# First version of the DLRM tower: table lookups, three pairwise-interaction layers and a three-layer MLP, in raw Bass with hand-placed semaphores

A Trainium2 kernel in raw Bass, reviewed for correctness before it was run.

## The reference

~~~python
import numpy as np
import jax
import jax.numpy as jnp
def _softmax(x, axis=-1):
    return jax.nn.softmax(x, axis=axis)
def _gelu(x):
    return jax.nn.gelu(x, approximate=True)
def _silu(x):
    return jax.nn.silu(x)
def _sigmoid(x):
    return jax.nn.sigmoid(x)
def _layernorm(x, axis=-1, eps=1e-05):
    m = jnp.mean(x, axis=axis, keepdims=True)
    v = jnp.var(x, axis=axis, keepdims=True)
    return (x - m) / jnp.sqrt(v + eps)
def _scatter_add(tgt, idx, src, axis=0):
    return tgt.at[idx].add(src)
def _segment_sum(src, seg, n):
    return jax.ops.segment_sum(src, seg, n)
kernel_name = 'mk_dlrm_tower_d1_rec_r8_5b49fd'
def setup_inputs(seed: int=0):
    np.random.seed(seed)
    _w = jnp.asarray
    def _rec_inputs():
        import jax
        import jax.numpy as jnp
        _tk = jax.random.key(seed)
        dense_ctx = jax.random.normal(jax.random.fold_in(_tk, 190), (512, 16), jnp.float32)
        ids = jnp.stack([jax.random.randint(jax.random.fold_in(_tk, 200 + f), (512,), 0, v, jnp.int32) for f, v in enumerate([12500, 125000, 1000, 12500, 125000, 1250, 12500, 1250, 12500, 125000, 1250, 1000, 1000, 1000, 12500, 1000, 1250, 1250, 12500, 1250, 12500, 1000, 1250, 1250, 12500, 1000, 1000, 1000, 1250, 1000, 1000, 1000])], axis=1)
        tbl_0 = 0.05 * jax.random.normal(jax.random.fold_in(_tk, 500 + 0), (12500, 64), jnp.float32)
        tbl_1 = 0.05 * jax.random.normal(jax.random.fold_in(_tk, 500 + 1), (125000, 64), jnp.float32)
        tbl_2 = 0.05 * jax.random.normal(jax.random.fold_in(_tk, 500 + 2), (1000, 64), jnp.float32)
        tbl_3 = 0.05 * jax.random.normal(jax.random.fold_in(_tk, 500 + 3), (12500, 64), jnp.float32)
        tbl_4 = 0.05 * jax.random.normal(jax.random.fold_in(_tk, 500 + 4), (125000, 64), jnp.float32)
        tbl_5 = 0.05 * jax.random.normal(jax.random.fold_in(_tk, 500 + 5), (1250, 64), jnp.float32)
        tbl_6 = 0.05 * jax.random.normal(jax.random.fold_in(_tk, 500 + 6), (12500, 64), jnp.float32)
        tbl_7 = 0.05 * jax.random.normal(jax.random.fold_in(_tk, 500 + 7), (1250, 64), jnp.float32)
        tbl_8 = 0.05 * jax.random.normal(jax.random.fold_in(_tk, 500 + 8), (12500, 64), jnp.float32)
        tbl_9 = 0.05 * jax.random.normal(jax.random.fold_in(_tk, 500 + 9), (125000, 64), jnp.float32)
        tbl_10 = 0.05 * jax.random.normal(jax.random.fold_in(_tk, 500 + 10), (1250, 64), jnp.float32)
        tbl_11 = 0.05 * jax.random.normal(jax.random.fold_in(_tk, 500 + 11), (1000, 64), jnp.float32)
        tbl_12 = 0.05 * jax.random.normal(jax.random.fold_in(_tk, 500 + 12), (1000, 64), jnp.float32)
        tbl_13 = 0.05 * jax.random.normal(jax.random.fold_in(_tk, 500 + 13), (1000, 64), jnp.float32)
        tbl_14 = 0.05 * jax.random.normal(jax.random.fold_in(_tk, 500 + 14), (12500, 64), jnp.float32)
        tbl_15 = 0.05 * jax.random.normal(jax.random.fold_in(_tk, 500 + 15), (1000, 64), jnp.float32)
        tbl_16 = 0.05 * jax.random.normal(jax.random.fold_in(_tk, 500 + 16), (1250, 64), jnp.float32)
        tbl_17 = 0.05 * jax.random.normal(jax.random.fold_in(_tk, 500 + 17), (1250, 64), jnp.float32)
        tbl_18 = 0.05 * jax.random.normal(jax.random.fold_in(_tk, 500 + 18), (12500, 64), jnp.float32)
        tbl_19 = 0.05 * jax.random.normal(jax.random.fold_in(_tk, 500 + 19), (1250, 64), jnp.float32)
        tbl_20 = 0.05 * jax.random.normal(jax.random.fold_in(_tk, 500 + 20), (12500, 64), jnp.float32)
        tbl_21 = 0.05 * jax.random.normal(jax.random.fold_in(_tk, 500 + 21), (1000, 64), jnp.float32)
        tbl_22 = 0.05 * jax.random.normal(jax.random.fold_in(_tk, 500 + 22), (1250, 64), jnp.float32)
        tbl_23 = 0.05 * jax.random.normal(jax.random.fold_in(_tk, 500 + 23), (1250, 64), jnp.float32)
        tbl_24 = 0.05 * jax.random.normal(jax.random.fold_in(_tk, 500 + 24), (12500, 64), jnp.float32)
        tbl_25 = 0.05 * jax.random.normal(jax.random.fold_in(_tk, 500 + 25), (1000, 64), jnp.float32)
        tbl_26 = 0.05 * jax.random.normal(jax.random.fold_in(_tk, 500 + 26), (1000, 64), jnp.float32)
        tbl_27 = 0.05 * jax.random.normal(jax.random.fold_in(_tk, 500 + 27), (1000, 64), jnp.float32)
        tbl_28 = 0.05 * jax.random.normal(jax.random.fold_in(_tk, 500 + 28), (1250, 64), jnp.float32)
        tbl_29 = 0.05 * jax.random.normal(jax.random.fold_in(_tk, 500 + 29), (1000, 64), jnp.float32)
        tbl_30 = 0.05 * jax.random.normal(jax.random.fold_in(_tk, 500 + 30), (1000, 64), jnp.float32)
        tbl_31 = 0.05 * jax.random.normal(jax.random.fold_in(_tk, 500 + 31), (1000, 64), jnp.float32)
        _rk = jax.random.fold_in(_tk, 7)
        W_top1 = 0.0606339 * jax.random.normal(jax.random.fold_in(_tk, 801), (272, 512), jnp.float32)
        W_top2 = 0.0441942 * jax.random.normal(jax.random.fold_in(_tk, 802), (512, 256), jnp.float32)
        W_top3 = 0.0625 * jax.random.normal(jax.random.fold_in(_tk, 803), (256, 1), jnp.float32)
        b_top1 = jnp.zeros((512,), jnp.float32)
        b_top2 = jnp.zeros((256,), jnp.float32)
        return (dense_ctx, ids, tbl_0, tbl_1, tbl_2, tbl_3, tbl_4, tbl_5, tbl_6, tbl_7, tbl_8, tbl_9, tbl_10, tbl_11, tbl_12, tbl_13, tbl_14, tbl_15, tbl_16, tbl_17, tbl_18, tbl_19, tbl_20, tbl_21, tbl_22, tbl_23, tbl_24, tbl_25, tbl_26, tbl_27, tbl_28, tbl_29, tbl_30, tbl_31, W_top1, b_top1, W_top2, b_top2, W_top3)
    dense_ctx, ids, tbl_0, tbl_1, tbl_2, tbl_3, tbl_4, tbl_5, tbl_6, tbl_7, tbl_8, tbl_9, tbl_10, tbl_11, tbl_12, tbl_13, tbl_14, tbl_15, tbl_16, tbl_17, tbl_18, tbl_19, tbl_20, tbl_21, tbl_22, tbl_23, tbl_24, tbl_25, tbl_26, tbl_27, tbl_28, tbl_29, tbl_30, tbl_31, W_top1, b_top1, W_top2, b_top2, W_top3 = _rec_inputs()
    def _L0_rec_setup():
        import jax, jax.numpy as jnp
        import numpy as np
        B, NF, EMB = (256, 32, 64)
        FEAT_MAP_DIM = [128, 128, 128]
        key = jax.random.key(seed)
        ks = jax.random.split(key, 7)
        inp = jax.random.normal(ks[0], (B, NF, EMB), dtype=jnp.float32)
        in_chs = [NF * NF, FEAT_MAP_DIM[0] // 2 * NF, FEAT_MAP_DIM[1] // 2 * NF]
        params = {}
        for i, (ic, oc) in enumerate(zip(in_chs, FEAT_MAP_DIM)):
            bound = 1.0 / np.sqrt(ic)
            params[f'W{i}'] = jax.random.uniform(ks[1 + 2 * i], (oc, ic), jnp.float32, -bound, bound)
            params[f'b{i}'] = jax.random.uniform(ks[2 + 2 * i], (oc,), jnp.float32, -bound, bound)
        return {'inp': inp, **params}
    _L0_rec_all = _L0_rec_setup()
    _L0_rec_in = {k: v for k, v in _L0_rec_all.items() if k in ('W0', 'b0', 'W1', 'b1', 'W2', 'b2')}
    del _L0_rec_all
    return {'dense_ctx': dense_ctx, 'ids': ids, 'tbl_0': tbl_0, 'tbl_1': tbl_1, 'tbl_2': tbl_2, 'tbl_3': tbl_3, 'tbl_4': tbl_4, 'tbl_5': tbl_5, 'tbl_6': tbl_6, 'tbl_7': tbl_7, 'tbl_8': tbl_8, 'tbl_9': tbl_9, 'tbl_10': tbl_10, 'tbl_11': tbl_11, 'tbl_12': tbl_12, 'tbl_13': tbl_13, 'tbl_14': tbl_14, 'tbl_15': tbl_15, 'tbl_16': tbl_16, 'tbl_17': tbl_17, 'tbl_18': tbl_18, 'tbl_19': tbl_19, 'tbl_20': tbl_20, 'tbl_21': tbl_21, 'tbl_22': tbl_22, 'tbl_23': tbl_23, 'tbl_24': tbl_24, 'tbl_25': tbl_25, 'tbl_26': tbl_26, 'tbl_27': tbl_27, 'tbl_28': tbl_28, 'tbl_29': tbl_29, 'tbl_30': tbl_30, 'tbl_31': tbl_31, 'W_top1': W_top1, 'b_top1': b_top1, 'W_top2': W_top2, 'b_top2': b_top2, 'W_top3': W_top3, 'L0_rec_W0': _L0_rec_in['W0'], 'L0_rec_b0': _L0_rec_in['b0'], 'L0_rec_W1': _L0_rec_in['W1'], 'L0_rec_b1': _L0_rec_in['b1'], 'L0_rec_W2': _L0_rec_in['W2'], 'L0_rec_b2': _L0_rec_in['b2']}
def reference(dense_ctx, ids, tbl_0, tbl_1, tbl_2, tbl_3, tbl_4, tbl_5, tbl_6, tbl_7, tbl_8, tbl_9, tbl_10, tbl_11, tbl_12, tbl_13, tbl_14, tbl_15, tbl_16, tbl_17, tbl_18, tbl_19, tbl_20, tbl_21, tbl_22, tbl_23, tbl_24, tbl_25, tbl_26, tbl_27, tbl_28, tbl_29, tbl_30, tbl_31, W_top1, b_top1, W_top2, b_top2, W_top3, L0_rec_W0, L0_rec_b0, L0_rec_W1, L0_rec_b1, L0_rec_W2, L0_rec_b2):
    import jax
    import jax.numpy as jnp
    def _L0_rec_ref(inp, W0, b0, W1, b1, W2, b2):
        import jax, jax.numpy as jnp
        import numpy as np
        B, NF, EMB = (256, 32, 64)
        FEAT_MAP_DIM = [128, 128, 128]
        nf = inp.shape[1]
        Ws, bs = ([W0, W1, W2], [b0, b1, b2])
        h = inp
        outs = []
        n_layers = len(Ws)
        for i, (W, b) in enumerate(zip(Ws, bs)):
            O, Hj = (W.shape[0], h.shape[1])
            Wr = W.reshape(O, Hj, nf)
            nxt = jnp.einsum('bjk,bzk,ojz->bok', h, inp, Wr) + b[None, :, None]
            if i != n_layers - 1:
                h, o = (nxt[:, :O // 2], nxt[:, O // 2:])
            else:
                o = nxt
            outs.append(o)
        out = jnp.concatenate(outs, axis=1)
        return jnp.sum(out, axis=2)
    e = jnp.stack([tbl_0[ids[:, 0]], tbl_1[ids[:, 1]], tbl_2[ids[:, 2]], tbl_3[ids[:, 3]], tbl_4[ids[:, 4]], tbl_5[ids[:, 5]], tbl_6[ids[:, 6]], tbl_7[ids[:, 7]], tbl_8[ids[:, 8]], tbl_9[ids[:, 9]], tbl_10[ids[:, 10]], tbl_11[ids[:, 11]], tbl_12[ids[:, 12]], tbl_13[ids[:, 13]], tbl_14[ids[:, 14]], tbl_15[ids[:, 15]], tbl_16[ids[:, 16]], tbl_17[ids[:, 17]], tbl_18[ids[:, 18]], tbl_19[ids[:, 19]], tbl_20[ids[:, 20]], tbl_21[ids[:, 21]], tbl_22[ids[:, 22]], tbl_23[ids[:, 23]], tbl_24[ids[:, 24]], tbl_25[ids[:, 25]], tbl_26[ids[:, 26]], tbl_27[ids[:, 27]], tbl_28[ids[:, 28]], tbl_29[ids[:, 29]], tbl_30[ids[:, 30]], tbl_31[ids[:, 31]]], axis=1)
    z = _L0_rec_ref(e, L0_rec_W0, L0_rec_b0, L0_rec_W1, L0_rec_b1, L0_rec_W2, L0_rec_b2)
    z = z.reshape(z.shape[0], -1)
    h = jnp.concatenate([z, dense_ctx], axis=1)
    h = jnp.maximum(h @ W_top1 + b_top1, 0.0)
    h = jnp.maximum(h @ W_top2 + b_top2, 0.0)
    y = h @ W_top3
    return y
_drawn_inputs = setup_inputs
def setup_inputs(seed=0):
    import zlib
    import numpy as np
    out = dict(_drawn_inputs(seed))
    spreads = {'b_top1': (0.0, 0.509), 'b_top2': (0.0, 0.1)}
    factors = {'tbl_0': 8.0,
     'tbl_1': 8.0,
     'tbl_2': 8.0,
     'tbl_3': 8.0,
     'tbl_4': 8.0,
     'tbl_5': 8.0,
     'tbl_6': 8.0,
     'tbl_7': 8.0,
     'tbl_8': 8.0,
     'tbl_9': 8.0,
     'tbl_10': 8.0,
     'tbl_11': 8.0,
     'tbl_12': 8.0,
     'tbl_13': 8.0,
     'tbl_14': 8.0,
     'tbl_15': 8.0,
     'tbl_16': 8.0,
     'tbl_17': 8.0,
     'tbl_18': 8.0,
     'tbl_19': 8.0,
     'tbl_20': 8.0,
     'tbl_21': 8.0,
     'tbl_22': 8.0,
     'tbl_23': 8.0,
     'tbl_24': 8.0,
     'tbl_25': 8.0,
     'tbl_26': 8.0,
     'tbl_27': 8.0,
     'tbl_28': 8.0,
     'tbl_29': 8.0,
     'tbl_30': 8.0,
     'tbl_31': 8.0,
     'L0_rec_W0': 3.111,
     'L0_rec_W1': 8.0,
     'L0_rec_W2': 8.0}
    for name, (base, spread) in spreads.items():
        noise = np.random.default_rng([zlib.crc32(name.encode()), seed]).standard_normal(out[name].shape)
        drawn = base * np.exp(spread * noise) if base else spread * noise
        out[name] = jnp.asarray(drawn.astype(out[name].dtype))
    for name, factor in factors.items():
        out[name] = (out[name] * factor).astype(out[name].dtype)
    return out
~~~

## The kernel

A first version; none has passed the check yet.

The kernel gathers 512×32 embedding rows and transposes them so that two samples share the 128 partitions. It then walks 16 steps of 16 tiles. Each step forms the 528 symmetric feature products once, takes the layer-0 hidden state from them through PE transposes and matmuls, and reduces over the embedding dimension early, so that layers 1 and 2 become small contractions of Gram-like sums. The next step's hidden state is interleaved with the current step's layer-2 matmuls, and buffers are reused by spilling weights and kept sums to DRAM. The summed outputs and dense features then go through the top MLP.

~~~python
from contextlib import ExitStack
import concourse.bass as bass
from concourse import mybir
FP32 = mybir.dt.float32
INT32 = mybir.dt.int32
ALU = mybir.AluOpType
ACT = mybir.ActivationFunctionType
B, NF, K = 512, 32, 64
C = 64
P = 128
DENSE = 16
GROUPS = B // P
TILES = 16
STEPS = B // 2 // TILES
QUARTERS = 4
FQ = NF // QUARTERS
PAIRS = NF * (NF + 1) // 2
COLS = PAIRS + NF
HALFCOLS = COLS // 2
CHUNKS = [(c, min(P, PAIRS - c)) for c in range(0, PAIRS, P)]
NCH = len(CHUNKS)
LOT = 4
BANK = 512
G1COLS, G0COLS = TILES * NF, 2 * (TILES // 4) * NF
KEEP = G1COLS + G0COLS
SLOTS = 4
FIRST_LOOKUPS = STEPS - QUARTERS
def pair_at(z):
    return 32 * z if z < 16 else 33 * (31 - z) + 1
def g2_segments():
    out = []
    for z in range(NF):
        low = min(z, 16)
        if low:
            out.append((z, pair_at(0) + z, 32, 0, low))
        if z > 16:
            out.append((z, pair_at(16) + z, -33, 16, z - 16))
        out.append((z, pair_at(z) + z, 1, z, NF - z))
    return out
def dlrm_tower(nc, dense_ctx, ids, tables, W_top1, b_top1, W_top2, b_top2, W_top3,
               W0, b0, W1, b1, W2, b2, y_out):
    ctx = ExitStack()
    with ctx:
        def sb(name, shape, dt=FP32):
            return ctx.enter_context(nc.sbuf_tensor(name, shape, dt))
        def ps(name, shape):
            return ctx.enter_context(nc.psum_tensor(name, shape, FP32))
        def sem(name):
            return ctx.enter_context(nc.semaphore(name))
        XCOLS, PCOLS = GROUPS * NF * K, TILES * COLS
        xp = sb("xp", [P, XCOLS + PCOLS])
        XT = xp[:, 0:XCOLS].rearrange("p (g z s) -> p g z s", g=GROUPS, z=NF)
        PX = xp[:, XCOLS:XCOLS + PCOLS].rearrange("p (t c) -> p t c", t=TILES)
        T_flat = sb("T_sb", [P, TILES * COLS])
        T_sb = T_flat[:, :].rearrange("p (t c) -> p t c", t=TILES)
        PT = sb("PT", [P, SLOTS, BANK])
        E_q = sb("E_q", [P, FQ, K])
        H_sb = sb("H_sb", [P, 2, BANK])
        H_bd = sb("H_bd", [P, TILES, P])
        W1_bd = sb("W1_bd", [P, NF, P])
        b1_bd = sb("b1_bd", [P, P])
        W0T = sb("W0T", [P, NCH, C])
        G2_flat = sb("G2_sb", [P, NF * B // 2])
        G2_sb = G2_flat[:, :].rearrange("p (y s) -> p y s", y=NF)
        kept = sb("kept", [P, KEEP])
        ident = sb("ident", [P, P])
        ids_0 = sb("ids_0", [P, NF], INT32)
        ids_g = sb("ids_g", [P, NF], INT32)
        Wt1 = sb("Wt1", [P, 2, 512])
        Wt1d = sb("Wt1d", [DENSE, 512])
        Wt2 = sb("Wt2", [P, 4, 256])
        Wt3 = sb("Wt3", [P, 2])
        dT = sb("dT", [DENSE, B])
        b0_col = sb("b0_col", [P, 1])
        zb = sb("zb", [P, 2])
        zb64 = sb("zb64", [P, 2])
        bt1 = sb("bt1", [P, 4])
        bt2 = sb("bt2", [P, 2])
        raw = XCOLS
        W0_raw = xp[:, raw:raw + 1024].rearrange("p (i z) -> p i z", z=NF)
        W1_raw = xp[:, raw + 1024:raw + 3072].rearrange("p (i z) -> p i z", z=NF)
        W2_raw = xp[:, raw + 3072:raw + 5120].rearrange("p (i z) -> p i z", z=NF)
        W0_sym = xp[0:C, raw + 5120:raw + 5120 + PAIRS]
        d_raw = xp[:, raw + 5888:raw + 5888 + GROUPS * DENSE].rearrange("p (g d) -> p g d", g=GROUPS)
        E_0 = G2_flat[:, 0:NF * K].rearrange("p (z k) -> p z k", z=NF)
        W2T_new = T_flat[:, 0:4096].rearrange("p (y o) -> p y o", y=NF)
        W0z_new = T_flat[:, 4096:6144].rearrange("p (y o) -> p y o", y=NF)
        W1h_new = T_flat[:, 6144:8192].rearrange("p (z o) -> p z o", z=NF)
        W2T = xp[:, 0:4096].rearrange("p (y o) -> p y o", y=NF)
        G01 = xp[:, 4096:4096 + STEPS * KEEP].rearrange("p (n c) -> p n c", n=STEPS)
        G1_all = G01[:, :, 0:G1COLS].rearrange("p n (z t) -> p n z t", z=NF)
        G0_all = G01[:, :, G1COLS:KEEP].rearrange("p n (h y q) -> p n h y q", h=2, y=NF)
        W0z = PT[:, :, :].rearrange("p a b -> p (a b)").rearrange("p (y o) -> p y o", y=NF)
        W1h = H_bd[:, :, :].rearrange("p a b -> p (a b)").rearrange("p (z o) -> p z o", z=NF)
        zA = T_flat[:, 0:512]
        zB = T_flat[:, 512:1024]
        h1 = T_flat[:, 1024:3072].rearrange("p (m b) -> p m b", m=4)
        h2 = T_flat[:, 3072:4096].rearrange("p (m b) -> p m b", m=2)
        y_sb = T_flat[0:1, 4096:4608]
        weights_out = nc.dram_tensor("weights_out", [P, 8192], FP32, kind="Internal").ap()
        kept_out = nc.dram_tensor("kept_out", [STEPS, P, KEEP], FP32, kind="Internal").ap()
        psT = ps("psT", [P, 4, BANK])
        psP = ps("psP", [P, 2, BANK])
        psH = ps("psH", [P, BANK])
        psG = ps("psG", [P, BANK])
        small_in = sem("small_in")
        w0_in, w1_in, w2_in = sem("w0_in"), sem("w1_in"), sem("w2_in")
        ids0_in, idsg_in = sem("ids0_in"), sem("idsg_in")
        zeroed = sem("zeroed")
        w0_sym = sem("w0_sym")
        zb_ready = sem("zb_ready")
        w_tr = sem("w_tr")
        w_evac = sem("w_evac")
        w_spilled = sem("w_spilled")
        first_rows = [sem(f"first_rows{q}") for q in range(QUARTERS)]
        rows_in = sem("rows_in")
        x_tr = sem("x_tr")
        x_evac = sem("x_evac")
        px_ready = sem("px_ready")
        p_tr = sem("p_tr")
        p_evac = sem("p_evac")
        p_used = sem("p_used")
        h_ready = sem("h_ready")
        h_evac = sem("h_evac")
        h_tr = sem("h_tr")
        hbd_ready = sem("hbd_ready")
        t_ready = sem("t_ready")
        t_evac = sem("t_evac")
        g0_ready = sem("g0_ready")
        g0_evac = sem("g0_evac")
        g1_kept = sem("g1_kept")
        kept_sent = sem("kept_sent")
        g2_ready = sem("g2_ready")
        g2_evac = sem("g2_evac")
        w2t_in, w0z_in, w1h_in, g01_in = sem("w2t_in"), sem("w0z_in"), sem("w1h_in"), sem("g01_in")
        z0_ready, z1_ready, z2_ready = sem("z0_ready"), sem("z1_ready"), sem("z2_ready")
        z_evac = sem("z_evac")
        h1_ready, h1_evac = sem("h1_ready"), sem("h1_evac")
        h2_ready, h2_evac = sem("h2_ready"), sem("h2_evac")
        y_ready, y_evac, y_sent = sem("y_ready"), sem("y_evac"), sem("y_sent")
        LOTS = 2 * 2 * NCH
        N_ZERO = 3
        W_BANKS = NF // 4 + NF // 8 + NF // 4 + 2
        SMALL = 13
        block = ctx.enter_context(nc.Block())
        @block.sync
        def _(sp):
            sp.dma_start(ids_0[:, :], ids[0:P, :]).then_inc(ids0_in, 16)
            sp.dma_start(W0_raw.rearrange("p i z -> p (i z)"), W0).then_inc(w0_in, 16)
            sp.dma_start(W1_raw.rearrange("p i z -> p (i z)"), W1).then_inc(w1_in, 16)
            sp.dma_start(W2_raw.rearrange("p i z -> p (i z)"), W2).then_inc(w2_in, 16)
            sp.dma_start(d_raw, dense_ctx.rearrange("(g p) d -> p g d", p=P)).then_inc(w2_in, 16)
            sp.dma_start(Wt1[:, :, :], W_top1[0:2 * P, :].rearrange("(a p) n -> p a n", p=P)).then_inc(small_in, 16)
            sp.dma_start(Wt1d[:, :], W_top1[2 * P:2 * P + DENSE, :]).then_inc(small_in, 16)
            sp.dma_start(Wt2[:, :, :], W_top2.rearrange("(a p) n -> p a n", p=P)).then_inc(small_in, 16)
            sp.dma_start(Wt3[:, :], W_top3.rearrange("(a p) o -> p (a o)", p=P),
                         allow_slow_non_contiguous=True).then_inc(small_in, 16)
            sp.dma_start(bt1[:, :], b_top1.rearrange("(m p) -> p m", p=P),
                         allow_slow_non_contiguous=True).then_inc(small_in, 16)
            sp.dma_start(bt2[:, :], b_top2.rearrange("(m p) -> p m", p=P),
                         allow_slow_non_contiguous=True).then_inc(small_in, 16)
            for lot in range(2):
                sp.dma_start(b0_col[C * lot:C * lot + C, :], b0[0:C].unsqueeze(1)).then_inc(small_in, 16)
            sp.dma_start(zb[0:C, 0:1], b0[C:P].unsqueeze(1)).then_inc(small_in, 16)
            sp.dma_start(zb[C:P, 0:1], b1[C:P].unsqueeze(1)).then_inc(small_in, 16)
            sp.dma_start(zb[:, 1:2], b2.unsqueeze(1)).then_inc(small_in, 16)
            sp.wait_ge(zeroed, N_ZERO)
            for h in range(2):
                sp.dma_start(b1_bd[C * h:C * h + C, C * h:C * h + C],
                             b1[0:C].unsqueeze(0).broadcast_to([C, C])).then_inc(small_in, 16)
            sp.wait_ge(w_evac, W_BANKS)
            sp.dma_start(weights_out, T_flat[:, 0:8192]).then_inc(w_spilled, 16)
            with sp.Fori(0, STEPS) as n:
                sp.wait_ge(g1_kept, n + 1)
                sp.wait_ge(g0_evac, n + 1)
                sp.dma_start(kept_out[bass.ds(n, 1), :, :].rearrange("a p c -> (a p) c"), kept[:, :])\
                  .then_inc(kept_sent, 16)
            sp.wait_ge(w_spilled, 16)
            sp.wait_ge(p_used, LOTS // 2 * STEPS)
            sp.dma_start(W0z.rearrange("p y o -> p (y o)"), weights_out[:, 4096:6144]).then_inc(w0z_in, 16)
            sp.wait_ge(px_ready, STEPS)
            sp.dma_start(W2T.rearrange("p y o -> p (y o)"), weights_out[:, 0:4096]).then_inc(w2t_in, 16)
            sp.wait_ge(g0_ready, STEPS)
            sp.dma_start(W1h.rearrange("p z o -> p (z o)"), weights_out[:, 6144:8192]).then_inc(w1h_in, 16)
            sp.wait_ge(kept_sent, 16 * STEPS)
            sp.dma_start(G01, kept_out.rearrange("n p c -> p n c")).then_inc(g01_in, 16)
            sp.wait_ge(y_evac, 1)
            sp.dma_start(y_out.rearrange("(g h s) o -> o h g s", g=GROUPS, h=2),
                         y_sb.rearrange("o (h g s) -> o h g s", h=2, g=GROUPS)).then_inc(y_sent, 16)
            sp.wait_ge(y_sent, 16)
        @block.gpsimd
        def _(pool):
            nc.gpsimd.memset(ident[:, :], 0.0).then_inc(zeroed, 1)
            nc.gpsimd.memset(b1_bd[:, :], 0.0).then_inc(zeroed, 1)
            nc.gpsimd.memset(H_bd[:, :, :], 0.0).then_inc(zeroed, 1)
            pool.wait_ge(zeroed, N_ZERO)
            nc.gpsimd.affine_select(out=ident[:, :], in_=ident[:, :], compare_op=ALU.not_equal, fill=1.0,
                                    base=0, pattern=[[-1, P]], channel_multiplier=1).then_inc(zeroed, 1)
            pool.wait_ge(ids0_in, 16)
            for z in range(NF):
                nc.gpsimd.indirect_dma_start(
                    out=E_0[:, z, :], out_offset=None, in_=tables[z],
                    in_offset=bass.IndirectOffsetOnAxis(ap=ids_0[:, z:z + 1], axis=0),
                ).then_inc(first_rows[z // FQ], 16)
            with pool.Fori(1, GROUPS) as g:
                pool.wait_ge(rows_in, 16 * NF * (g - 1))
                pool.dma_start(ids_g[:, :], ids[bass.ds(g * P, P), :]).then_inc(idsg_in, 16)
                pool.wait_ge(idsg_in, 16 * g)
                for q in range(QUARTERS):
                    pool.wait_ge(x_tr, QUARTERS * g + q)
                    for z in range(FQ * q, FQ * q + FQ):
                        nc.gpsimd.indirect_dma_start(
                            out=E_q[:, z - FQ * q, :], out_offset=None, in_=tables[z],
                            in_offset=bass.IndirectOffsetOnAxis(ap=ids_g[:, z:z + 1], axis=0),
                        ).then_inc(rows_in, 16)
        @block.tensor
        def _(pe):
            mm = nc.tensor.matmul
            def transposed_to(out, rows, first, eye):
                n = rows.shape[1]
                return mm(out[first:first + n], rows, eye, start=True, stop=True, tile_position=(0, first))
            def x_transposes(rows, bank):
                for a in range(FQ):
                    for h in range(2):
                        last = transposed_to(psP[:, bank, K * a:K * a + K], rows[:, a, :], C * h,
                                             ident[:, C * h:C * h + C])
                last.then_inc(x_tr, 1)
            def lot_transposes(m, pr, c, lot):
                k = (pr * NCH + c) * 2 + lot
                c0, cn = CHUNKS[c]
                if k >= 2:
                    pe.wait_ge(p_evac, LOTS * m + k - 1)
                for a in range(LOT):
                    tile = (2 * pr + lot) * LOT + a
                    last = nc.tensor.transpose(psP[0:cn, k % 2, P * a:P * a + P],
                                               PX[:, tile, c0:c0 + cn], ident[:, :])
                last.then_inc(p_tr, 1)
            def h_matmuls(m, pr, c):
                cn = CHUNKS[c][1]
                k = (pr * NCH + c) * 2
                pe.wait_ge(p_evac, LOTS * m + k + 2)
                for lot in range(2):
                    last = mm(psH[C * lot:C * lot + C, :], W0T[0:cn, c, :], PT[0:cn, (k + lot) % SLOTS, :],
                              start=(c == 0), stop=(c == NCH - 1), tile_position=(0, C * lot))
                last.then_inc(p_used, 1)
                if c == NCH - 1:
                    pe.nop().then_inc(h_ready, 1)
            def h_transposes(m, pr):
                pe.wait_ge(h_evac, 2 * m + pr + 1)
                for a in range(LOT):
                    last = nc.tensor.transpose(psT[:, pr, P * a:P * a + P], H_sb[:, pr, P * a:P * a + P],
                                               ident[:, :])
                last.then_inc(h_tr, 1)
            def next_h(m, g2):
                for pr in range(2):
                    for c in range(NCH):
                        for lot in range(2):
                            lot_transposes(m, pr, c, lot)
                        if c == 0 and pr == 1:
                            h_matmuls(m, 0, NCH - 1)
                            g2(2)
                            h_transposes(m, 0)
                        if c == 1 and pr == 1:
                            h_matmuls(m, 1, 0)
                        elif c:
                            h_matmuls(m, pr, c - 1)
                        g2(5)
                h_matmuls(m, 1, NCH - 1)
                g2(3)
                h_transposes(m, 1)
            count = [0]
            def next_bank():
                k = count[0]
                count[0] += 1
                if k >= 4:
                    pe.wait_ge(w_evac, k - 3)
                return psT[:, k % 4, :]
            pe.wait_ge(zeroed, N_ZERO + 1)
            pe.wait_ge(w1_in, 16)
            for z in range(0, NF, 4):
                bank = next_bank()
                for a in range(4):
                    for h in range(2):
                        last = transposed_to(bank[:, P * a:P * a + P], W1_raw[:, 0:C, z + a], C * h, ident[:, :])
                last.then_inc(w_tr, 1)
            pe.wait_ge(w0_in, 16)
            for y in range(0, NF, 8):
                bank = next_bank()
                for a in range(8):
                    for j in range(4):
                        last = transposed_to(bank[:, C * a:C * a + C], W0_raw[:, :, y + a], NF * j, ident[:, C:P])
                last.then_inc(w_tr, 1)
            pe.wait_ge(w2_in, 32)
            for y in range(0, NF, 4):
                bank = next_bank()
                for a in range(4):
                    for h in range(2):
                        last = transposed_to(bank[:, P * a:P * a + P], W2_raw[:, 0:C, y + a], C * h, ident[:, :])
                last.then_inc(w_tr, 1)
            bank = next_bank()
            for g in range(GROUPS):
                last = nc.tensor.transpose(bank[0:DENSE, P * g:P * g + P], d_raw[:, g, :], ident[:, :])
            last.then_inc(w_tr, 1)
            pe.wait_ge(w0_sym, 3)
            bank = next_bank()
            for c, (c0, cn) in enumerate(CHUNKS):
                last = nc.tensor.transpose(bank[0:cn, C * c:C * c + C], W0_sym[:, c0:c0 + cn], ident[0:C, 0:C])
            last.then_inc(w_tr, 1)
            for q in range(QUARTERS):
                pe.wait_ge(first_rows[q], 16 * FQ)
                if q >= 2:
                    pe.wait_ge(x_evac, q - 1)
                x_transposes(E_0[:, FQ * q:FQ * q + FQ, :], q % 2)
            pe.wait_ge(w_evac, W_BANKS)
            pe.wait_ge(px_ready, 1)
            next_h(0, lambda count: None)
            pe.wait_ge(small_in, 16 * (SMALL))
            def step(n, lookups, last_step):
                if lookups:
                    pe.wait_ge(rows_in, 16 * FQ * (n + 1))
                    pe.wait_ge(p_evac, LOTS * (n + 1))
                    x_transposes(E_q, 1)
                pe.wait_ge(hbd_ready, 4 * (n + 1))
                pe.wait_ge(g0_evac, n)
                for t in range(TILES):
                    if t >= 2:
                        pe.wait_ge(t_evac, TILES * n + t - 1)
                    for a in range(2):
                        last = mm(psT[:, 2 * (t % 2) + a, 0:HALFCOLS], H_bd[:, t, :],
                                  PX[:, t, HALFCOLS * a:HALFCOLS * (a + 1)], start=True, stop=True)
                    last.then_inc(t_ready, 1)
                pe.wait_ge(g2_evac, n)
                mm(psG[:, :], b1_bd[:, :], PX[:, :, PAIRS:COLS], start=True, stop=False)
                pe.wait_ge(t_evac, TILES * (n + 1))
                for t in range(TILES):
                    for h in range(2):
                        x = PX[C * h:C * h + C, t, PAIRS:COLS]
                        j, q = t % 4, t // 4
                        last = mm(psT[NF * j:NF * j + NF, 2 + h, NF * q:NF * q + NF], x, x,
                                  start=True, stop=True, tile_position=(C * h, NF * j))
                last.then_inc(g0_ready, 1)
                segments = g2_segments()
                done = [0]
                G = psG[:, :].rearrange("p (t y) -> p t y", y=NF)
                def g2(count):
                    for z, col, by, y, cnt in segments[done[0]:done[0] + count]:
                        end = col + by * cnt if by > 0 else col + by * (cnt - 1) - 1
                        last = mm(G[:, :, y:y + cnt], W1_bd[:, z, :], T_sb[:, :, col:min(end, COLS):by],
                                  start=False, stop=(done[0] == len(segments) - 1))
                        done[0] += 1
                        if done[0] == len(segments):
                            last.then_inc(g2_ready, 1)
                g2(26)
                if not last_step:
                    pe.wait_ge(px_ready, n + 2)
                    if lookups:
                        pe.wait_ge(x_evac, QUARTERS + n + 1)
                    next_h(n + 1, g2)
                g2(len(segments))
            with pe.Fori(0, FIRST_LOOKUPS) as n:
                step(n, True, False)
            with pe.Fori(FIRST_LOOKUPS, STEPS - 1) as n:
                step(n, False, False)
            step(STEPS - 1, False, True)
            pe.wait_ge(w0z_in, 16)
            pe.wait_ge(w1h_in, 16)
            pe.wait_ge(g01_in, 16)
            pe.wait_ge(t_evac, TILES * STEPS)
            for z in range(NF):
                for h in range(2):
                    for j in (2 * h, 2 * h + 1):
                        r = slice(NF * j, NF * j + NF)
                        last0 = mm(psT[0:C, j, 0:P].rearrange("p (h n q) -> p n h q", h=2, n=STEPS),
                                   W0z[r, z, :], G0_all[r, :, :, z, :],
                                   start=(z == 0), stop=(z == NF - 1), tile_position=(NF * j, 0))
                    r = slice(C * h, C * h + C)
                    last1 = mm(psP[C:P, h, 0:256].rearrange("p (n t) -> p n t", n=STEPS),
                               W1h[r, z, :], G1_all[r, :, z, :],
                               start=(z == 0), stop=(z == NF - 1), tile_position=(C * h, C))
            last0.then_inc(z0_ready, 1)
            last1.then_inc(z1_ready, 1)
            pe.wait_ge(w2t_in, 16)
            pe.wait_ge(g2_evac, STEPS)
            for y in range(NF):
                for h in range(2):
                    r = slice(C * h, C * h + C)
                    last = mm((psH, psG)[h][:, 0:256], W2T[r, y, :], G2_sb[r, y, :],
                              start=(y == 0), stop=(y == NF - 1), tile_position=(C * h, 0))
            last.then_inc(z2_ready, 1)
            pe.wait_ge(z_evac, 8)
            for m in range(4):
                cols = slice(P * m, P * m + P)
                mm(psT[:, m, :], Wt1[:, 0, cols], zA, start=True, stop=False)
                mm(psT[:, m, :], Wt1[:, 1, cols], zB, start=False, stop=False)
                mm(psT[:, m, :], Wt1d[:, cols], dT[:, :], start=False, stop=True).then_inc(h1_ready, 1)
            for a in range(4):
                pe.wait_ge(h1_evac, a + 1)
                for m in range(2):
                    last = mm(psP[:, m, :], Wt2[:, a, P * m:P * m + P], h1[:, a, :],
                              start=(a == 0), stop=(a == 3))
            last.then_inc(h2_ready, 1)
            pe.wait_ge(h2_evac, 2)
            for a in range(2):
                last = mm(psH[0:1, :], Wt3[:, a:a + 1], h2[:, a, :], start=(a == 0), stop=(a == 1))
            last.then_inc(y_ready, 1)
        @block.scalar
        def _(act):
            copy = nc.scalar.copy
            act.wait_ge(zeroed, N_ZERO)
            act.wait_ge(w0_sym, 1)
            k = 0
            for z in range(0, NF, 4):
                bank = psT[:, k % 4, :].rearrange("p (a o) -> p a o", a=4)
                act.wait_ge(w_tr, k + 1)
                for h in range(2):
                    copy(W1_bd[C * h:C * h + C, z:z + 4, C * h:C * h + C], bank[C * h:C * h + C, :, 0:C])
                copy(W1h_new[:, z:z + 4, :], bank[:, :, C:P]).then_inc(w_evac, 1)
                k += 1
            for y in range(0, NF, 8):
                act.wait_ge(w_tr, k + 1)
                copy(W0z_new[:, y:y + 8, :], psT[:, k % 4, :].rearrange("p (a o) -> p a o", a=8))\
                    .then_inc(w_evac, 1)
                k += 1
            for y in range(0, NF, 4):
                act.wait_ge(w_tr, k + 1)
                copy(W2T_new[:, y:y + 4, :], psT[:, k % 4, :].rearrange("p (a o) -> p a o", a=4))\
                    .then_inc(w_evac, 1)
                k += 1
            act.wait_ge(w_tr, k + 1)
            copy(dT[:, :].rearrange("d (h g s) -> d g h s", h=2, g=GROUPS),
                 psT[0:DENSE, k % 4, :].rearrange("d (g h s) -> d g h s", g=GROUPS, h=2)).then_inc(w_evac, 1)
            k += 1
            act.wait_ge(w_tr, k + 1)
            copy(W0T[:, 0:NCH - 1, :], psT[:, k % 4, 0:C * (NCH - 1)].rearrange("p (c i) -> p c i", i=C))
            cn = CHUNKS[-1][1]
            copy(W0T[0:cn, NCH - 1, :], psT[0:cn, k % 4, C * (NCH - 1):C * NCH]).then_inc(w_evac, 1)
            act.wait_ge(small_in, 16 * (SMALL))
            def lot_copies(m, pr, c):
                cn = CHUNKS[c][1]
                for lot in range(2):
                    k = (pr * NCH + c) * 2 + lot
                    act.wait_ge(p_tr, LOTS * m + k + 1)
                    if not (isinstance(m, int) and m == 0 and k < SLOTS):
                        act.wait_ge(p_used, LOTS // 2 * m + k // 2 - 1)
                    copy(PT[0:cn, k % SLOTS, :], psP[0:cn, k % 2, :]).then_inc(p_evac, 1)
            def h_copy(m, pr):
                act.wait_ge(h_ready, 2 * m + pr + 1)
                nc.scalar.activation(H_sb[:, pr, :], psH[:, :], ACT.Identity, bias=b0_col[:, :])\
                    .then_inc(h_evac, 1)
            def h_blocks(m, pr):
                act.wait_ge(h_tr, 2 * m + pr + 1)
                for h in range(2):
                    r = slice(C * h, C * h + C)
                    out = H_bd[r, 2 * LOT * pr:2 * LOT * (pr + 1), C * h:C * h + C]
                    copy(out.rearrange("p (l a) i -> p l a i", l=2),
                         psT[r, pr, :].rearrange("p (a l i) -> p l a i", l=2, i=C)).then_inc(hbd_ready, 1)
            def next_h(m):
                for pr in range(2):
                    for c in range(NCH):
                        lot_copies(m, pr, c)
                        if c == 0 and pr == 1:
                            h_copy(m, 0)
                            h_blocks(m, 0)
                h_copy(m, 1)
                h_blocks(m, 1)
            next_h(0)
            act.wait_ge(w_spilled, 16)
            def step(n, last_step):
                act.wait_ge(g2_ready, n)
                act.wait_ge(g1_kept, n)
                for t in range(TILES):
                    act.wait_ge(t_ready, TILES * n + t + 1)
                    copy(T_sb[:, t, :].rearrange("p (a c) -> p a c", a=2),
                         psT[:, 2 * (t % 2):2 * (t % 2) + 2, 0:HALFCOLS]).then_inc(t_evac, 1)
                if not last_step:
                    next_h(n + 1)
                act.wait_ge(g2_ready, n + 1)
                copy(G2_sb[:, :, bass.ds(n * TILES, TILES)],
                     psG[:, :].rearrange("p (t y) -> p y t", y=NF)).then_inc(g2_evac, 1)
            with act.Fori(0, STEPS - 1) as n:
                step(n, False)
            step(STEPS - 1, True)
            act.wait_ge(zb_ready, 1)
            act.wait_ge(z0_ready, 1)
            for j in range(4):
                nc.scalar.activation(zA[0:C, j:B:4], psT[0:C, j, 0:P], ACT.Identity,
                                     bias=zb64[0:C, 0:1]).then_inc(z_evac, 1)
            act.wait_ge(z1_ready, 1)
            for h in range(2):
                nc.scalar.activation(zA[C:P, 256 * h:256 * h + 256], psP[C:P, h, 0:256], ACT.Identity,
                                     bias=zb64[C:P, 0:1]).then_inc(z_evac, 1)
            act.wait_ge(z2_ready, 1)
            for h in range(2):
                nc.scalar.activation(zB[:, 256 * h:256 * h + 256], (psH, psG)[h][:, 0:256], ACT.Identity,
                                     bias=zb64[:, 1:2]).then_inc(z_evac, 1)
            for m in range(4):
                act.wait_ge(h1_ready, m + 1)
                nc.scalar.activation(h1[:, m, :], psT[:, m, :], ACT.Relu, bias=bt1[:, m:m + 1])\
                    .then_inc(h1_evac, 1)
            act.wait_ge(h2_ready, 1)
            for m in range(2):
                nc.scalar.activation(h2[:, m, :], psP[:, m, :], ACT.Relu, bias=bt2[:, m:m + 1])\
                    .then_inc(h2_evac, 1)
            act.wait_ge(y_ready, 1)
            copy(y_sb, psH[0:1, :]).then_inc(y_evac, 1)
        @block.vector
        def _(dve):
            tt = nc.vector.tensor_tensor
            nc.vector.memset(W1_bd[:, :, :], 0.0).then_inc(w0_sym, 1)
            dve.wait_ge(w0_in, 16)
            for z in range(NF - 1):
                at = pair_at(z)
                tt(W0_sym[:, at + z + 1:at + NF], W0_raw[0:C, z, z + 1:NF], W0_raw[0:C, z + 1:NF, z], ALU.add)
            flat = W0_raw[0:C, :, :].rearrange("p i z -> p (i z)")
            nc.vector.tensor_copy(W0_sym[:, 0:33 * 15 + 1:33], flat[:, 0:33 * 15 + 1:33]).then_inc(w0_sym, 1)
            last_at = pair_at(31) + 31
            nc.vector.tensor_copy(W0_sym[:, last_at:last_at + 32 * 15 + 1:32],
                                  flat[:, 33 * 31:33 * 15:-33]).then_inc(w0_sym, 1)
            dve.wait_ge(small_in, 16 * (SMALL))
            nc.vector.tensor_scalar_mul(zb64[:, :], zb[:, :], float(K)).then_inc(zb_ready, 1)
            def x_copy(bank, out):
                nc.vector.tensor_copy(out, psP[:, bank, :].rearrange("p (a s) -> p a s", a=FQ)).then_inc(x_evac, 1)
            def products(xt):
                for z in range(NF):
                    at = pair_at(z)
                    tt(PX[:, :, at + z:at + NF], xt(z, NF).rearrange("p z s -> p s z"),
                       xt(z, z + 1).rearrange("p z s -> p s z").broadcast_to([P, TILES, NF - z]), ALU.mult)
                nc.vector.tensor_copy(PX[:, :, PAIRS:COLS], xt(0, NF).rearrange("p z s -> p s z"))\
                    .then_inc(px_ready, 1)
            for q in range(QUARTERS):
                dve.wait_ge(x_tr, q + 1)
                x_copy(q % 2, XT[:, 0, FQ * q:FQ * q + FQ, :])
            dve.wait_ge(x_evac, QUARTERS)
            dve.wait_ge(w_tr, W_BANKS)
            products(lambda a, b: XT[:, 0, a:b, 0:TILES])
            X_rows = xp[:, 0:XCOLS].rearrange("p (u s) -> p u s", s=K)
            def keep(n):
                dve.wait_ge(t_evac, TILES * (n + 1))
                dve.wait_ge(kept_sent, 16 * n)
                nc.vector.tensor_copy(kept[:, 0:G1COLS].rearrange("p (z t) -> p t z", z=NF),
                                      T_sb[:, :, PAIRS:COLS]).then_inc(g1_kept, 1)
                for h in range(2):
                    c0 = G1COLS + h * G0COLS // 2
                    last = nc.vector.tensor_copy(
                        kept[:, c0:c0 + G0COLS // 2].rearrange("p (y q) -> p q y", y=NF),
                        psT[:, 2 + h, 0:G0COLS // 2].rearrange("p (q y) -> p q y", y=NF))
                last.then_inc(g0_evac, 1)
            def step(g, q, n, lookups):
                if lookups:
                    dve.wait_ge(x_tr, QUARTERS + n + 1)
                    x_copy(1, X_rows[:, bass.ds((g + 1) * NF + q * FQ, FQ), :])
                    dve.wait_ge(x_evac, QUARTERS + n + 1)
                dve.wait_ge(g0_ready, n + 1)
                if q < QUARTERS - 1:
                    products(lambda a, b: X_rows[:, bass.ds(g * NF + a, b - a), TILES * (q + 1):TILES * (q + 2)])
                else:
                    products(lambda a, b: X_rows[:, bass.ds((g + 1) * NF + a, b - a), 0:TILES])
                keep(n)
            with dve.Fori(0, GROUPS - 1) as g:
                for q in range(QUARTERS):
                    step(g, q, QUARTERS * g + q, True)
            for q in range(QUARTERS - 1):
                step(GROUPS - 1, q, QUARTERS * (GROUPS - 1) + q, False)
            dve.wait_ge(g0_ready, STEPS)
            keep(STEPS - 1)
_TABLES = [f"tbl_{f}" for f in range(NF)]
_INS = ["dense_ctx", "ids", *_TABLES, "W_top1", "b_top1", "W_top2", "b_top2", "W_top3",
        "L0_rec_W0", "L0_rec_b0", "L0_rec_W1", "L0_rec_b1", "L0_rec_W2", "L0_rec_b2"]
def kernel(**inputs):
    import numpy as _np
    import concourse.bacc as _bacc
    from concourse import mybir as _mybir
    from concourse.bass_utils import run_bass_kernel_spmd as _run
    nc = _bacc.Bacc("TRN2", target_bir_lowering=False, num_devices=1)
    arrays, aps = {}, {}
    for name in _INS:
        a = _np.ascontiguousarray(inputs[name])
        arrays[f"in_{name}"] = a
        aps[name] = nc.dram_tensor(f"in_{name}", a.shape, _mybir.dt.from_np(a.dtype), kind="ExternalInput").ap()
    y = nc.dram_tensor("y", [B, 1], _mybir.dt.float32, kind="ExternalOutput").ap()
    dlrm_tower(nc, aps["dense_ctx"], aps["ids"], [aps[t] for t in _TABLES],
               aps["W_top1"], aps["b_top1"], aps["W_top2"], aps["b_top2"], aps["W_top3"],
               aps["L0_rec_W0"], aps["L0_rec_b0"], aps["L0_rec_W1"], aps["L0_rec_b1"],
               aps["L0_rec_W2"], aps["L0_rec_b2"], y)
    r = _run(nc, [arrays], core_ids=[0])
    return r.results[0]["y"]
~~~

## The check

The check is the build for the chip, then a run in the instruction-level simulator with its race detector on. The run must end, and the outputs must be finite and agree with the reference within bounds. The ways it can end:

A. it passes
B. a data race: two accesses to the same memory (SBUF, PSUM or DRAM) that nothing orders, a PSUM bank conflict among them
C. a semaphore race: a wait that different increments can meet, or an increment or clear that is not ordered with a wait and can change what the wait sees
D. deadlock or hang: instructions wait on each other for ever, whether the build finds the cycle, the simulator stops, or the run times out
E. NaN or inf turns up in an output or on the way
F. wrong values: finite, but they differ from the reference by more than the check allows
G. a read of memory that was never written or still holds another tile's data, or an access out of bounds
H. the build refuses the kernel: no space, an operand or instruction that the hardware rules do not allow, or a check of the builder such as low-precision accumulation
I. the chip stops the program with an error

## The review, before the run

**Least trusted: the `psH` hand-off.** `h_matmuls` writes `psH` on PE and ends with `last.then_inc(p_used, 1)`. On the last chunk it adds `pe.nop().then_inc(h_ready, 1)`. ACT's `h_copy` waits only on `h_ready` before it reads all of `psH`.

The Trainium skill's PSUM page says a nop belongs to the sequencer. It waits for earlier instructions to be dispatched, not completed, so its increment does not show that the matmul has landed.

No other wait covers the gap:
- Before `h_copy(m, 0)`, ACT's last `p_used` wait is for k = 10, 11, so 10m+5-1 = 10m+4. That covers chunks 0 to 3 only.
- Before `h_copy(m, 1)`, the last wait is for k = 18, 19, so 10m+8. Matmul pair 9, the last chunk, is again uncovered.
- `p_used` for the last chunk is on the matmul itself, but ACT does not wait for that value here.

The final accumulating PE write and the ACT read therefore share bank `psH` with only a nop between them. This first occurs in `next_h(0)`. If the detector treats a nop as ordered behind PE completion, this closes.

**Other PSUM banks, found ordered.**
- `psP`: lot k waits `p_evac` ≥ 20m+k-1. `x_transposes` on bank 1 waits 20(n+1), and PE waits `x_evac` before `next_h` reuses the bank.
- `psT` banks 0/1: `hbd_ready` ≥ 4(n+1), two increments per half. Banks 2/3: `g0_evac` ≥ n, and `t_evac` ≥ 16(n+1) before the G0 matmuls.
- `psG`: `g2_evac` ≥ n before `start=True`, `g2_ready` before the ACT copy.
- Matmuls on different row tiles (G0, z0, z1, z2) go to different banks. The two `psH` groups sit in different quadrants.

**SBUF reuse, found ordered.**
- Raw weights lie under `PX`. DVE waits `w_tr` ≥ 8+4+8+2 = 22 before `products`.
- `PX(n)` is overwritten after `g0_ready` ≥ n+1, its last PE read.
- `PT` slot k%4 waits `p_used` ≥ 10m+k//2-1, which is the lot four earlier.
- `H_bd` is rewritten only after ACT has waited all 16 `t_ready` of the step.
- `T_sb` waits `g2_ready` and `g1_kept` ≥ n. The spill is covered by `w_spilled`.
- `E_q` waits `x_tr` ≥ 4g+q. `ids_g` waits all earlier rows.
- `kept` waits `kept_sent` ≥ 16n, with one DMA in flight.
- The late loads into `PT`, `xp` and `H_bd` follow `p_used` = 160, `px_ready` = 16 and `g0_ready` = 16. `G01` also follows `kept_sent` = 256.
- DVE's reads of its own `XT` writes wait on `x_evac`.

**Counts and liveness.** There are 13 `small_in` DMAs, waited only at 208. Each `first_rows` semaphore takes 8 gathers and is waited at 128. The 12 lookup steps agree on Pool, PE and DVE. `g2_segments` gives 1+32+45 = 78 pieces; the calls offer 26+55 before a final flush. `px_ready` is 1+12+3 = 16. No wait cycle appears: ACT and PE meet in the same order through lots, `h_copy`, `h_tr` and `g2_ready`.

**Layouts and values.** The packed triangle fills 16×33 = 528 slots. The diagonals at steps 33 and 32 match their source slices, the one at step 32 a reversed slice. Columns are (h, g, s) in `dT`, `zA`, `zB` and the `y` store. For z0, index 4(64h+4n+q)+j matches `zA[0:C, j:B:4]`. The output biases in `zb` are scaled by 64, and `b1` enters G2 through `b1_bd`. Everything is fp32.

**Initialisation and space.** `H_bd`, `W1_bd`, `b1_bd` and `ident` are zeroed and waited for. `W0T` is read only on its 16 written rows in the last chunk. SBUF is about 194,000 bytes per partition and PSUM exactly eight banks. Negative-step slices are a small build risk.

Chances: A 34%, B 50%, C 2%, D 3%, E 1%, F 4%, G 1%, H 4%, I 1%.

Forecast: B

## The result

The version failed with a data race.

~~~text
PsumBankConflict: PSUM bank conflict (core 0): Activation READ(psH) and the earlier PE WRITE(psH) both use PSUM bank 6, partitions 0-31, and nothing orders them: the earlier instruction is PE instruction #386 and engine Activation is only synchronized with PE instructions through #385. Two engines may not access one 2048-byte PSUM bank within the same 32-partition quadrant at the same time, reads included and whether or not their bytes overlap (here partitions 0-63 on PE and 0-127 on Activation): the bank is one single-ported RAM per partition and the hardware does not arbitrate. On trn2 the NEFF runs to completion and NRT reports TRAINIUM_NC_ERROR_TYPE_PSUM_COLLISION (NRT_EXEC_COMPLETED_WITH_ERR, code 1004), a colliding read can return corrupted data and a colliding Activation or DVE write is mostly dropped; measured for every pairing of a PE write, an Activation read or write and a DVE read or write in one block, clean across quadrants and across banks. Order the two with a semaphore wait, or put them on different banks. (neuron-cc's scheduler fences such pairs, in a pass concourse does not run; Tile serializes the accesses to each PSUM bank.)
Prior Instruction I-770 :  PE Matmult wait:S[p_evac]>=10 out=[dt.float32@psH_set:[[512, 64], [1, 512]]] in=[dt.float32@PT_set:[[2048, 16], [1, 512]], dt.float32@W0T_set+256:[[320, 16], [1, 64]]] start_tensor_calc=False stop_tensor_calc=True tile_size=(32, 64) tile_position=(0, 0) 
Current Instruction I-2199 : ACT Activation wait:S[h_ready]>=1 out=[dt.float32@H_sb_set:[[1024, 128], [1, 512]]] in=[dt.float32@psH_set:[[512, 128], [1, 512]], dt.float32@b0_col_set:[[1, 128], [1, 1]], 1, 0] func=ActivationFunctionType.Identity  update:S[h_evac]++1
~~~

## The repair

A later version passed the same check. Against the failing version:

~~~diff
--- before.py
+++ after.py
@@ -114,13 +114,13 @@
         w_spilled = sem("w_spilled")
         first_rows = [sem(f"first_rows{q}") for q in range(QUARTERS)]
         rows_in = sem("rows_in")
+        lookups_begun = sem("lookups_begun")
         x_tr = sem("x_tr")
         x_evac = sem("x_evac")
         px_ready = sem("px_ready")
         p_tr = sem("p_tr")
         p_evac = sem("p_evac")
         p_used = sem("p_used")
-        h_ready = sem("h_ready")
         h_evac = sem("h_evac")
         h_tr = sem("h_tr")
         hbd_ready = sem("hbd_ready")
@@ -208,6 +208,7 @@
                 pool.wait_ge(idsg_in, 16 * g)
                 for q in range(QUARTERS):
                     pool.wait_ge(x_tr, QUARTERS * g + q)
+                    pool.sem_inc(lookups_begun, 1)
                     for z in range(FQ * q, FQ * q + FQ):
                         nc.gpsimd.indirect_dma_start(
                             out=E_q[:, z - FQ * q, :], out_offset=None, in_=tables[z],
@@ -243,8 +244,6 @@
                     last = mm(psH[C * lot:C * lot + C, :], W0T[0:cn, c, :], PT[0:cn, (k + lot) % SLOTS, :],
                               start=(c == 0), stop=(c == NCH - 1), tile_position=(0, C * lot))
                 last.then_inc(p_used, 1)
-                if c == NCH - 1:
-                    pe.nop().then_inc(h_ready, 1)
             def h_transposes(m, pr):
                 pe.wait_ge(h_evac, 2 * m + pr + 1)
                 for a in range(LOT):
@@ -329,16 +328,6 @@
                         last = mm(psT[:, 2 * (t % 2) + a, 0:HALFCOLS], H_bd[:, t, :],
                                   PX[:, t, HALFCOLS * a:HALFCOLS * (a + 1)], start=True, stop=True)
                     last.then_inc(t_ready, 1)
-                pe.wait_ge(g2_evac, n)
-                mm(psG[:, :], b1_bd[:, :], PX[:, :, PAIRS:COLS], start=True, stop=False)
-                pe.wait_ge(t_evac, TILES * (n + 1))
-                for t in range(TILES):
-                    for h in range(2):
-                        x = PX[C * h:C * h + C, t, PAIRS:COLS]
-                        j, q = t % 4, t // 4
-                        last = mm(psT[NF * j:NF * j + NF, 2 + h, NF * q:NF * q + NF], x, x,
-                                  start=True, stop=True, tile_position=(C * h, NF * j))
-                last.then_inc(g0_ready, 1)
                 segments = g2_segments()
                 done = [0]
                 G = psG[:, :].rearrange("p (t y) -> p t y", y=NF)
@@ -350,6 +339,17 @@
                         done[0] += 1
                         if done[0] == len(segments):
                             last.then_inc(g2_ready, 1)
+                pe.wait_ge(g2_evac, n)
+                mm(psG[:, :], b1_bd[:, :], PX[:, :, PAIRS:COLS], start=True, stop=False)
+                pe.wait_ge(t_evac, TILES * (n + 1))
+                g2(1)
+                for t in range(TILES):
+                    for h in range(2):
+                        x = PX[C * h:C * h + C, t, PAIRS:COLS]
+                        j, q = t % 4, t // 4
+                        last = mm(psT[NF * j:NF * j + NF, 2 + h, NF * q:NF * q + NF], x, x,
+                                  start=True, stop=True, tile_position=(C * h, NF * j))
+                last.then_inc(g0_ready, 1)
                 g2(26)
                 if not last_step:
                     pe.wait_ge(px_ready, n + 2)
@@ -444,7 +444,7 @@
                         act.wait_ge(p_used, LOTS // 2 * m + k // 2 - 1)
                     copy(PT[0:cn, k % SLOTS, :], psP[0:cn, k % 2, :]).then_inc(p_evac, 1)
             def h_copy(m, pr):
-                act.wait_ge(h_ready, 2 * m + pr + 1)
+                act.wait_ge(p_used, LOTS // 2 * m + NCH * (pr + 1))
                 nc.scalar.activation(H_sb[:, pr, :], psH[:, :], ACT.Identity, bias=b0_col[:, :])\
                     .then_inc(h_evac, 1)
             def h_blocks(m, pr):
~~~

## Which parts matter

Each of these was run through the same check:

- only the part of the repair at lines 117 to 117 (from `x_tr = sem("x_tr")`) of the failing version: failed with a data race, as before
- only the part of the repair at lines 246 to 247 (from `if c == NCH - 1:`) of the failing version: deadlocked ("DeadlockException: Deadlock detected! / simulate(): machine quiescent with 43 timeline(s) still parked — deadlock: /   core 0 I-2193: parked on SemWait { wait: SyncWait { sync_type: semaphore, id: 123, ant_name: Some("h_ready"), wait_mode: sem_ge_imm, wait_value: Some(1), wait_reg: None }, receive_overhead_ns: 8 }")
- only the part of the repair at lines 332 to 341 (from `pe.wait_ge(g2_evac, n)`) of the failing version: failed with a data race, as before
- the repair without its part at lines 123 to 123 (from `h_ready = sem("h_ready")`) of the failing version: passed the check
- the repair without its part at lines 211 to 211 (from `for z in range(FQ * q, FQ * q + FQ):`) of the failing version: passed the check

## Why

The fault is the hand-off of `psH` from PE to ACT. In `h_matmuls` the last matmul of a chunk carries `last.then_inc(p_used, 1)`. After the last chunk, however, ACT was signalled by a separate instruction: `pe.nop().then_inc(h_ready, 1)`. ACT's `h_copy` waits only with `act.wait_ge(h_ready, 2 * m + pr + 1)` and then reads all of `psH`. The Trainium skill, page "PSUM — Partial Sum Buffer", says that a nop is handled by the sequencer, which waits only until earlier instructions are dispatched. An increment on it therefore does not show that the matmul has completed.

The message can be placed exactly. The PE instruction waits for `p_evac` >= 10, which is `LOTS * m + k + 2` with m = 0 and k = 8, so pr = 0 and c = 4. It reads 16 partitions of `PT`, which is the last chunk (528 - 512 = 16), and it has stop set and start clear. Its tile position (0, 0) and partitions 0-63 make it the lot 0 matmul. The ACT instruction waits for `h_ready` >= 1, which is `h_copy(0, 0)`.

The limit of #385 fits the code order. In `next_h(0)`, PE issues the transposes of lots 10 and 11 and then `h_matmuls(0, 0, 4)`. Before `h_copy(0, 0)`, ACT has waited for `p_tr` >= 12, set by the last transpose of lot 11. That transpose stands directly before the matmul in code order, so it is very likely #385. ACT's `p_used` wait at k = 11 is for 4, which covers chunks 0 to 3 only. Nothing else orders the last chunk's two matmuls before the read. By the same reading, `h_copy(m, 1)` had a like hole: ACT's last `p_used` wait before it is for 10m+8, and PE issues the matmuls of chunks 8 and 9 (counted from 0) after the transposes of lot 19, so both chunks were uncovered; the run stopped earlier, so no run shows that one separately.

The curing line is the new wait in `h_copy`: `act.wait_ge(p_used, LOTS // 2 * m + NCH * (pr + 1))`. It asks for 10m+5 and 10m+10, the counts reached when the fifth and tenth chunks' lot 1 matmuls complete. Matmuls complete in program order by the skill's tensor engine page ("TensorE: Matmul & The Clock Gate"), so lot 0 is covered too. The dependency now hangs on the producing instruction, so this is a cure and does not merely quiet the check.

Deleting the nop is clean-up that goes with that line. Alone, it deadlocked: the parked instruction waits for `h_ready` >= 1, which in ACT's order is `h_copy(0, 0)`. The only increment of `h_ready` stood on PE at the end of `h_matmuls` and was gone, so nothing could ever release the wait. PE would then stop at `h_transposes(0, 0)`, which follows those matmuls and waits for `h_evac`.

The other parts:
- Declaring `lookups_begun` alone left the race as it was. The repair without its `sem_inc` passed, and the diff shows no waiter on it.
- Leaving `h_ready` declared made no difference: the repair without that deletion passed.
- Removing the `g2_evac` to `g0_ready` block at its old place, alone, left the race as before.

The evidence does not settle two things. The new `h_copy` wait by itself was not run; by the code it would close this hand-off. The full move of the G0 matmuls behind `g2(1)` was not run separately, and the repair without that move was not run either. No part of it touches `psH` or ACT's wait, so it cannot explain the reported conflict, but whether it matters for anything else is not shown.

## On a chip

It could do harm on a chip. The Trainium skill's page "PSUM — Partial Sum Buffer" calls an increment on a trailing nop after a matmul unsafe, and reports measured collisions of a PE write with an ACT read that end in status 1004 and mostly wrong data. Whether the two accesses would overlap in time in this kernel was not run; a read that came early without colliding could still take `psH` without its last chunk.

## The review in hindsight

The review forecast B and named the right bank, pair of engines and first occurrence. The deciding step was to ask which instruction carries the increment that `h_copy` waits for: "ACT's `h_copy` waits only on `h_ready` before it reads all of `psH`", with `h_ready` on `pe.nop()`. It then computed that the nearest `p_used` wait, 10m+4, stops one chunk short, which the message bears out.

One gap: "No other wait covers the gap" was argued from `p_used` alone. The latest PE event ACT had seen was `p_tr` >= 12, from the transposes of lot 11. Those stand directly before `h_matmuls(0, 0, 4)` in `next_h`, so the conclusion holds, but the claim needed that check. For `h_copy(m, 1)` the review named only pair 9, while its own count of 10m+8 leaves pair 8 uncovered as well.

It left open whether the detector might treat the nop as ordered behind the matmul. The run answers that: it does not.

## What to carry to other kernels

For every PSUM tile handed to another engine, find the exact instruction that carries the increment the reader waits for; it should be the last producing matmul, or a later matmul or a drain, not a bare nop placed after it. When that matmul already increments a counter, have the reader wait for the right count of that counter, as the repair does with `p_used`. If the separate signal is removed, move its waiter in the same change: removing the nop alone deadlocked.
